# A change to a kernel

A Trainium2 kernel in raw Bass. Each change is traced through the code before it is run; then its result is given, and at the end why.

## The inputs

From the reference program:

~~~python
kernel_name = 'mk_seq_postln_d1_jaxref_r4_0ffbc5'
_drawn_inputs = setup_inputs
def setup_inputs(seed: int=0):
    np.random.seed(seed)
    _w = jnp.asarray
    def _L0_attn_setup():
        import math
        import jax, jax.numpy as jnp
        import numpy as np
        NUM_HEAD = 16
        EMB = 512
        HEAD_DIM = EMB // NUM_HEAD
        B, T = (2, 512)
        def get_slopes(n):
            start = 2 ** (-2 ** (-(math.log2(n) - 3)))
            return np.array([start * start ** i for i in range(n)], dtype=np.float32)
        key = jax.random.key(seed)
        ks = jax.random.split(key, 5)
        x = jax.random.normal(ks[0], (B, T, EMB), jnp.float32)
        def w(k, scale=0.02):
            return jax.random.normal(k, (EMB, EMB), jnp.float32) * scale
        return {'x': x, 'Wq': w(ks[1]), 'bq': jnp.zeros((EMB,), jnp.float32), 'Wk': w(ks[2]), 'bk': jnp.zeros((EMB,), jnp.float32), 'Wv': w(ks[3]), 'bv': jnp.zeros((EMB,), jnp.float32), 'Wo': w(ks[4], scale=0.02 / math.sqrt(24)), 'bo': jnp.zeros((EMB,), jnp.float32)}
    _L0_attn_in = _L0_attn_setup()
    def _L0_ffn_setup():
        import jax, jax.numpy as jnp
        import numpy as np
        D_MODEL = 512
        D_FF = 2048
        N_EXPERTS = 4
        B, S = (2, 512)
        key = jax.random.key(seed)
        ks = jax.random.split(key, 6)
        scale = 0.02
        return {'hidden_states': jax.random.normal(ks[0], (B, S, D_MODEL), dtype=jnp.float32), 'Wr': jax.random.normal(ks[1], (D_MODEL, N_EXPERTS), dtype=jnp.float32) * scale, 'br': jnp.zeros((N_EXPERTS,), dtype=jnp.float32), 'Wg': jax.random.normal(ks[2], (N_EXPERTS, D_MODEL, D_FF), dtype=jnp.float32) * scale, 'Wu': jax.random.normal(ks[3], (N_EXPERTS, D_MODEL, D_FF), dtype=jnp.float32) * scale, 'Wd': jax.random.normal(ks[4], (N_EXPERTS, D_FF, D_MODEL), dtype=jnp.float32) * scale}
    _L0_ffn_in = _L0_ffn_setup()
    _d = {'L0_attn_x': _L0_attn_in['x'], 'L0_attn_Wq': _L0_attn_in['Wq'], 'L0_attn_bq': _L0_attn_in['bq'], 'L0_attn_Wk': _L0_attn_in['Wk'], 'L0_attn_bk': _L0_attn_in['bk'], 'L0_attn_Wv': _L0_attn_in['Wv'], 'L0_attn_bv': _L0_attn_in['bv'], 'L0_attn_Wo': _L0_attn_in['Wo'], 'L0_attn_bo': _L0_attn_in['bo'], 'L0_ffn_Wr': _L0_ffn_in['Wr'], 'L0_ffn_br': _L0_ffn_in['br'], 'L0_ffn_Wg': _L0_ffn_in['Wg'], 'L0_ffn_Wu': _L0_ffn_in['Wu'], 'L0_ffn_Wd': _L0_ffn_in['Wd']}
    _x0 = _d['L0_attn_x']
    _d['L0_attn_x'] = jax.random.normal(jax.random.fold_in(jax.random.key(seed), 1), (4, 512, 512), dtype=_x0.dtype)
    del _x0
    return _d
def setup_inputs(seed=0):
    import zlib
    import numpy as np
    out = dict(_drawn_inputs(seed))
    spreads = {'L0_attn_bq': (0.0, 0.8),
     'L0_attn_bk': (0.0, 0.8),
     'L0_attn_bv': (0.0, 0.8),
     'L0_attn_bo': (0.0, 0.1),
     'L0_ffn_br': (0.0, 0.394)}
    factors = {'L0_attn_Wq': 8.0, 'L0_attn_Wk': 8.0, 'L0_attn_Wv': 4.601, 'L0_attn_Wo': 3.733}
    for name, (base, spread) in spreads.items():
        noise = np.random.default_rng([zlib.crc32(name.encode()), seed]).standard_normal(out[name].shape)
        drawn = base * np.exp(spread * noise) if base else spread * noise
        out[name] = jnp.asarray(drawn.astype(out[name].dtype))
    for name, factor in factors.items():
        out[name] = (out[name] * factor).astype(out[name].dtype)
    return out
~~~

## The kernel

This version passes the check below. Parts that the changes do not touch are left out, as marked.

~~~python
import math
from collections import deque
from contextlib import ExitStack
import numpy as np
import concourse.bass as bass
from concourse import mybir
F32 = mybir.dt.float32
F32R = mybir.dt.float32r
I32 = mybir.dt.int32
U32 = mybir.dt.uint32
ALU = mybir.AluOpType
ACT = mybir.ActivationFunctionType
AX_X = mybir.AxisListType.X
P = 128
NB, SEQ, D = 4, 512, 512
NH = 16
HD = D // NH
GH = P // HD
KT = D // P
QT = SEQ // P
NG = NB * (NH // GH)
GPB = NH // GH
NT = NB * QT
NE, FF = 4, 2048
NS = NT + NE - 1
NC = FF // P
ROW = D + 4
TRASH = 4095
EPS = 1e-5
MASKED = -1e30
C_FULL, C_SLOT, C_TOKEN, C_QSCALE = 0, NT, NT + NS, NT + NS + NT
N_SMALL = C_QSCALE + KT
class Signal:
    def __init__(self, ctx, nc, name):
        self.sem = ctx.enter_context(nc.semaphore(name))
        self.value = 0
class Lane:
    def __init__(self):
        self.steps = []
        self.waited = {}
    def wait(self, *tickets):
        for signal, value in tickets:
            if self.waited.get(signal, 0) < value:
                self.waited[signal] = value
                self.steps.append(lambda eng, s=signal.sem, v=value: eng.wait_ge(s, v))
    def run(self, make, signal=None, by=1):
        if signal is None:
            self.steps.append(make)
            return None
        self.steps.append(lambda eng: make(eng).then_inc(signal.sem, by))
        signal.value += by
        return (signal, signal.value)
    def emit(self, eng):
        for step in self.steps:
            step(eng)
class Map:
    def __init__(self, nc, at):
        self.nc, self.at = nc, (at + 31) // 32 * 32
    def put(self, name, shape, dtype):
        t = self.nc.alloc_sbuf_tensor_at(name, shape, dtype, offset=self.at)
        self.at += (4 * int(np.prod(shape[1:])) + 31) // 32 * 32
        return t
def slopes():
    start = 2 ** (-2 ** (-(math.log2(NH) - 3)))
    return [float(np.float32(start * start ** i)) for i in range(NH)]
def build(nc, x, Wq, bq, Wk, bk, Wv, bv, Wo, bo, Wr, br, Wg, Wu, Wd,
          c_ident, c_dist, c_before, c_small, c_qscale, out):
    SLOPE = slopes()
    xs_dram = nc.dram_tensor("xs_scratch", (NS * P, ROW), F32, kind="Internal").ap()
# ... lines 70 to 72 left out
    with ExitStack() as ctx:
        ctx.enter_context(nc.allow_non_contiguous_dma(reason="small vectors laid across partitions"))
        def signal(name):
            return Signal(ctx, nc, name)
        banks = [ctx.enter_context(nc.psum_tensor(f"bank{i}", [P, 512], F32)) for i in range(8)]
        pe, act, dve, pool, sp = (Lane() for _ in range(5))
        base = nc._sbuf_addr_for_side("left")
        keep = Map(nc, base)
        ident = keep.put("ident", [P, P], F32)
        small = keep.put("small", [P, N_SMALL], F32)
        logits = keep.put("logits", [P, NT, NE], F32)
# ... lines 84 to 90 left out
        mhalf = keep.put("mhalf", [P, 1], F32)
        x1_map = Map(nc, keep.at)
        x1 = x1_map.put("x1", [P, NT, ROW], F32)
        w_raw = Map(nc, keep.at).put("w_raw", [P, 4, KT, D], F32)
        p1 = Map(nc, x1_map.at)
        WK, WQ, WV, WO = range(4)
        w_hi = p1.put("w_hi", [P, 4, KT, D], F32R)
        w_lo = p1.put("w_lo", [P, 4, KT, D], F32R)
        dist = p1.put("dist", [P, SEQ], F32)
        x_tok = p1.put("x_tok", [P, 2, QT, D], F32)
        xT_hi = p1.put("xT_hi", [P, KT, SEQ], F32R)
        xT_lo = p1.put("xT_lo", [P, KT, SEQ], F32R)
        qk_hi = p1.put("qk_hi", [P, 2, 2, SEQ], F32R)
        qk_lo = p1.put("qk_lo", [P, 2, 2, SEQ], F32R)
        vT = p1.put("vT", [P, SEQ], F32)
        v = p1.put("v", [P, 2, QT, GH, 2 * HD], F32R)
        route = Map(nc, p1.at).put("route", [P, 12, NT, NE], F32)
        scores = p1.put("scores", [P, 2, SEQ], F32)
        probs = p1.put("probs", [P, 2, SEQ], F32)
        pT_hi = p1.put("pT_hi", [P, 2, SEQ], F32R)
        pT_lo = p1.put("pT_lo", [P, 2, SEQ], F32R)
        o_tok = p1.put("o_tok", [P, 2, QT, D], F32)
        oT_hi = p1.put("oT_hi", [P, KT, P], F32R)
        oT_lo = p1.put("oT_lo", [P, KT, P], F32R)
        res = p1.put("res", [P, D], F32)
        x1T = p1.put("x1T", [P, KT, P], F32)
        bo_row = p1.put("bo_row", [P, D], F32)
        pv_hi = p1.put("pv_hi", [P, 2, GH, HD], F32)
        pv_sum = p1.put("pv_sum", [P, 2, GH, HD], F32)
        bias_col = p1.put("bias_col", [P, 3, GPB], F32)
        wr = p1.put("wr", [P, KT, NE], F32)
        br_row = p1.put("br_row", [P, NE], F32)
        neg_max = p1.put("neg_max", [P, 4], F32)
        row_sum = p1.put("row_sum", [P, 2, GH], F32)
        row_inv = p1.put("row_inv", [P, 2, GH], F32)
        qscale = p1.put("qscale", [P, D], F32)
        before = p1.put("before", [P, P], F32)
        ones = p1.put("ones", [P, P], F32)
        filler_row = p1.put("filler_row", [P, ROW], F32)
        assert p1.at <= nc._sbuf_addr_for_side("right"), p1.at
        s_x = [signal(f"x_loaded{i}") for i in range(2)]
        s_w = [signal(f"w_loaded{i}") for i in range(4)]
        s_const, s_const2 = signal("constants_loaded"), signal("late_constants_loaded")
        s_fill = signal("scratch_prefilled")
        s_pool = signal("pool_setup")
        s_whi, s_wlo = signal("w_hi_done"), signal("w_lo_done")
        s_scores, s_biased, s_exp = signal("scores_done"), signal("biased_done"), signal("exp_done")
        s_pT, s_pThi, s_pTlo = signal("pT_done"), signal("pT_hi_done"), signal("pT_lo_done")
        s_pv, s_pvhi, s_pvsum, s_o = signal("pv_done"), signal("pv_hi_copied"), signal("pv_summed"), signal("o_done")
        s_inv = signal("row_inverse_done")
        s_side = signal("side_products_done")
        s_side_act, s_side_dve, s_side_pool = signal("side_act"), signal("side_dve"), signal("side_pool")
        s_route = signal("route_dve")
        T = {}
        def load(dst, src, sig, lane=sp):
            return lane.run(lambda e: e.dma_start(dst, src), sig, 16)
        def load_x(b):
            return load(x_tok[:, b % 2, :, :], x_rows[b], s_x[b % 2])
        T["x", 0] = load_x(0)
        for t, src in ((ident[:, :], c_ident), (small[:, :], c_small)):
            load(t, src, s_const)
        for n, vec in enumerate((bk, bq, bv)):
# ... lines 153 to 164 left out
        pool.run(lambda e: e.memset(ones[:, :], 1.0), s_pool)
        T["zero"] = pool.run(lambda e: e.memset(filler_row[:, :], 0.0), s_pool)
        pool.wait(T["zero"])
        T["fill"] = pool.run(lambda e: e.memset(filler_row[:, D + 1:D + 2], float(TRASH)), s_pool)
        pool.wait(T["const2"])
        T["bq"] = pool.run(lambda e: e.tensor_tensor(bias_col[:, 1, :], bias_col[:, 1, :],
# ... lines 171 to 176 left out
        for s in range(NS):
            T["scratch"] = load(xs_rows[:, s, :], filler_row[:, :], s_fill)
        def split_weight(n, hi_lane, lo_lane, need):
            hi_lane.wait(need)
            if hi_lane is act:
                T["whi", n] = act.run(lambda e: e.activation(w_hi[:, n, :, :], w_raw[:, n, :, :], ACT.Copy), s_whi)
            else:
                T["whi", n] = pool.run(lambda e: e.tensor_copy(w_hi[:, n, :, :], w_raw[:, n, :, :]), s_pool)
            lo_lane.wait(T["whi", n], need)
            sig = s_wlo if lo_lane is dve else s_pool
            T["wlo", n] = lo_lane.run(lambda e: e.tensor_tensor(
                w_lo[:, n, :, :], w_raw[:, n, :, :], w_hi[:, n, :, :].bitcast(F32), ALU.subtract), sig)
# ... lines 189 to 191 left out
        def flush():
            for job, bank, done in side["after"]:
                side["free"][bank] = job["read"](side_banks[bank], done)
                side["later"].extend(job.get("later", []))
            side["after"] = []
        def flush_later(n=None):
            while side["later"] and (n is None or n > 0):
                side["later"].popleft()()
                n = None if n is None else n - 1
        def ticket(*key):
            key = key if len(key) > 1 else key[0]
            if key not in T:
                flush()
            if key not in T:
                flush_later()
            return T[key]
        def side_work(budget):
            while budget > 0 and (side["left"] or queue):
                if not side["left"]:
                    job = queue.popleft()
                    bank = side["n"] % 2
                    side["n"] += 1
                    if any(b == bank for _, b, _ in side["after"]):
                        flush()
                    pe.wait(*side["free"][bank])
                    pe.wait(*[ticket(*k) for k in job["need"]])
                    side.update(job=job, bank=bank, left=list(job["matmuls"]))
                cost, make = side["left"].pop(0)
                bank = side["bank"]
                last = not side["left"]
                done = pe.run(lambda e, m=make, t=side_banks[bank]: m(e, t), s_side if last else None)
                budget -= cost
                if last:
                    T[side["job"]["name"]] = done
                    side["after"].append((side["job"], bank, done))
        def queued_cost():
            return sum(c for c, _ in side["left"]) + sum(c for j in queue for c, _ in j["matmuls"])
        def transposes(src):
            return [(53, lambda e, t, j=j: e.transpose(t[:, j * P:(j + 1) * P], src(j), ident[:, :]))
                    for j in range(4)]
        def hi_lo_products(st_hi, st_lo, mv_hi, mv_lo, ns):
            steps = [(a, b, k) for k in range(KT) for a, b in ((st_hi, mv_hi), (st_lo, mv_hi), (st_hi, mv_lo))]
            return [(ns, lambda e, t, a=a, b=b, k=k, n=n: e.matmul(t[:, :], a(k), b(k), start=(n == 0),
                                                                   stop=(n == len(steps) - 1)))
                    for n, (a, b, k) in enumerate(steps)]
        def split_read(hi, lo, key, hi_wait, lo_wait):
            def read(bank, done):
                act.wait(done, *hi_wait())
                T[key + ("hi",)] = a = act.run(lambda e: e.activation(hi, bank[:, :], ACT.Copy), s_side_act)
                dve.wait(a, *lo_wait())
                T[key + ("lo",)] = b = dve.run(lambda e: e.tensor_tensor(lo, bank[:, :], hi.bitcast(F32),
                                                                         ALU.subtract), s_side_dve)
                return [a, b]
            return read
        def xT_job(b, k):
            free = (lambda: [T["VT", b * GPB - 1]]) if b else (lambda: [])
            return {"name": ("xT", b, k), "need": [("x", b), ("const",)],
                    "matmuls": transposes(lambda j: x_tok[:, b % 2, j, k * P:(k + 1) * P]),
                    "read": split_read(xT_hi[:, k, :], xT_lo[:, k, :], ("xT", b, k), free, free)}
        def project_job(kind, g):
# ... lines 252 to 255 left out
            def read(bank, done):
                if kind == "VT":
                    act.wait(done, *([T["V", g - 1]] if g else []))
                    T["vT", g] = a = act.run(lambda e: e.activation(vT[:, :], bank[:, :], ACT.Identity, bias=bias),
                                             s_side_act)
# ... lines 261 to 274 left out
        def v_job(g):
            def read(bank, done):
                src = bank[:, :].rearrange("p (j h d) -> p j h d", j=QT, h=GH)
                hi, lo = v[:, g % 2, :, :, 0:HD], v[:, g % 2, :, :, HD:2 * HD]
                free = [T["pv_group", g - 2]] if g >= 2 else []
                act.wait(done, *free)
                a = act.run(lambda e: e.activation(hi, src, ACT.Copy), s_side_act)
                dve.wait(a, *free)
                T["v", g] = d = dve.run(lambda e: e.tensor_tensor(lo, src, hi.bitcast(F32), ALU.subtract), s_side_dve)
                return [a, d]
            return {"name": ("V", g), "need": [("vT", g)],
                    "matmuls": transposes(lambda j: vT[:, j * P:(j + 1) * P]), "read": read}
        def oT_job(t):
            b, i = divmod(t, QT)
            free = (lambda: [T["OP", t - 1]]) if t else (lambda: [])
            return {"name": ("OT", t), "need": [("o", b * GPB + m, i) for m in range(GPB)],
                    "matmuls": transposes(lambda k: o_tok[:, b % 2, i, k * P:(k + 1) * P]),
                    "read": split_read(oT_hi[:, :, :].rearrange("p k n -> p (k n)"),
                                       oT_lo[:, :, :].rearrange("p k n -> p (k n)"), ("OT", t), free, free)}
        def layer_norm(src, dst, slot, sig, free=()):
            def moments():
                dve.wait(T["ln_in", slot])
                a = dve.run(lambda e: e.bn_stats(stats[:, slot % 2, :], src), sig)
                dve.wait(a)
                a = dve.run(lambda e: e.bn_aggr(mv[:, slot % 2, :], stats[:, slot % 2, :]), sig)
                pool.wait(a)
                a = pool.run(lambda e: e.tensor_scalar(rstd[:, slot % 2, 0:1], mv[:, slot % 2, 1:2], EPS, None,
                                                       ALU.add), s_side_pool)
                pool.wait(a, T["mhalf"])
                T["rstd", slot] = pool.run(lambda e: e.tensor_tensor(rstd[:, slot % 2, 1:2], rstd[:, slot % 2, 0:1],
                                                                     mhalf[:, :], ALU.pow), s_side_pool)
            def normalise():
                dve.wait(T["rstd", slot], *free)
                T["ln", slot] = dve.run(lambda e: e.tensor_scalar(
                    dst, src, mv[:, slot % 2, 0:1], rstd[:, slot % 2, 1:2], ALU.subtract, ALU.mult), sig)
# ... lines 310 to 313 left out
            def read(bank, done):
                dve.wait(done, T["x+bo", b])
                T["ln_in", t] = T["res", t] = a = dve.run(lambda e: e.tensor_tensor(
                    res[:, :], bank[:, :], x_tok[:, b % 2, i, :], ALU.add), s_side_dve)
                return [a]
# ... lines 319 to 324 left out
        def x1T_job(t):
            def read(bank, done):
                act.wait(done, *([T["logit", t - 1]] if t else []))
                T["x1T", t] = a = act.run(lambda e: e.activation(x1T[:, :, :].rearrange("p k n -> p (k n)"),
                                                                 bank[:, :], ACT.Copy), s_side_act)
                return [a]
            return {"name": ("x1t", t), "need": [("ln", t)],
                    "matmuls": transposes(lambda k: x1[:, t, k * P:(k + 1) * P]), "read": read}
        def logit_job(t):
            def read(bank, done):
                dve.wait(done)
                T["logits", t] = a = dve.run(lambda e: e.tensor_tensor(logits[:, t, :], bank[:, 0:NE], br_row[:, :],
                                                                       ALU.add), s_side_dve)
                return [a]
            return {"name": ("logit", t), "need": [("x1T", t)],
                    "matmuls": [(107, lambda e, bank, k=k: e.matmul(bank[:, 0:NE], x1T[:, k, :], wr[:, k, :],
                                                                    start=(k == 0), stop=(k == KT - 1)))
                                for k in range(KT)], "read": read}
        units = [(g, i, h) for g in range(NG) for i in range(QT) for h in range(GH)]
        def unit_scores(u):
            g, i, h = units[u]
            rows, width = slice(h * HD, (h + 1) * HD), (i + 1) * P
            bank = banks[u % 2]
            pe.wait(ticket("Q", g, "lo"), ticket("K", g, "lo"))
            if u >= 2:
                pe.wait(T["biased", u - 2])
            q, k = slice(i * P, (i + 1) * P), slice(0, width)
            for n, (a, c) in enumerate(((qk_hi, qk_hi), (qk_lo, qk_hi), (qk_hi, qk_lo))):
                T["s", u] = pe.run(lambda e, n=n, a=a, c=c: e.matmul(
                    bank[:, 0:width], a[rows, g % 2, 1, q], c[rows, g % 2, 0, k], start=(n == 0), stop=(n == 2)),
                    s_scores if n == 2 else None)
            if i == QT - 1 and h == GH - 1:
                T["scores", g] = T["s", u]
            dve.wait(T["s", u], T["const2"])
            if u >= 2:
                dve.wait(T["exp", u - 2])
            T["biased", u] = dve.run(lambda e: e.tensor_tensor_reduce(
                out=scores[:, u % 2, 0:width], in0=bank[:, 0:width], in1=dist[:, SEQ - width:SEQ],
                scale=-SLOPE[(g % GPB) * GH + h], scalar=3e38, op0=ALU.add, op1=ALU.min,
                accum_out=neg_max[:, u % 4:u % 4 + 1]), s_biased)
            act.wait(T["biased", u])
            if u >= 2:
                act.wait(T["pT", u - 2])
            q2 = (g * QT + i) % 2
            if h == 0 and g * QT + i >= 2:
                act.wait(T["inv", g * QT + i - 2])
            T["exp", u] = act.run(lambda e: e.activation(
                probs[:, u % 2, 0:width], scores[:, u % 2, 0:width], ACT.Exp, scale=-1.0,
                bias=neg_max[:, u % 4:u % 4 + 1], accum_out=row_sum[:, q2, h:h + 1]), s_exp)
        def unit_transpose(u):
            g, i, h = units[u]
            width = (i + 1) * P
            bank = banks[2 + u % 2]
            pe.wait(T["exp", u])
            if u >= 2:
                pe.wait(T["pThi", u - 2], T["pTlo", u - 2])
            for j in range(i + 1):
                T["pT", u] = pe.run(lambda e, j=j: e.transpose(
                    bank[:, j * P:(j + 1) * P], probs[:, u % 2, j * P:(j + 1) * P], ident[:, :]),
                    s_pT if j == i else None)
            hi, lo = pT_hi[:, u % 2, 0:width], pT_lo[:, u % 2, 0:width]
            free = [T["pv", u - 2]] if u >= 2 else []
            act.wait(T["pT", u], *free)
            T["pThi", u] = act.run(lambda e: e.activation(hi, bank[:, 0:width], ACT.Copy), s_pThi)
            dve.wait(T["pThi", u], *free)
            T["pTlo", u] = dve.run(lambda e: e.tensor_tensor(lo, bank[:, 0:width], hi.bitcast(F32),
                                                             ALU.subtract), s_pTlo)
        def unit_values(u):
            g, i, h = units[u]
            qi = g * QT + i
            bank = banks[4 + qi % 2]
            pe.wait(T["pTlo", u], ticket("v", g))
            if h == 0 and qi >= 2:
                pe.wait(T["pvsum", qi - 2])
            for j in range(i + 1):
                blk = slice(j * P, (j + 1) * P)
                pe.run(lambda e, j=j, blk=blk: e.matmul(
                    bank[:, h * 2 * HD:(h + 1) * 2 * HD], pT_hi[:, u % 2, blk], v[:, g % 2, j, h, :],
                    start=(j == 0), stop=False))
                T["pv", u] = pe.run(lambda e, j=j, blk=blk: e.matmul(
                    bank[:, h * 2 * HD:h * 2 * HD + HD], pT_lo[:, u % 2, blk], v[:, g % 2, j, h, 0:HD],
                    start=False, stop=(j == i)), s_pv if j == i else None)
            if i == QT - 1 and h == GH - 1:
                T["pv_group", g] = T["pv", u]
            if h < GH - 1:
                return
            parts = bank[:, 0:2 * P].rearrange("p (h s d) -> p h s d", h=GH, s=2)
            act.wait(T["pv", u])
            if qi >= 2:
                act.wait(T["pvsum", qi - 2])
            T["pvhi", qi] = act.run(lambda e: e.activation(pv_hi[:, qi % 2, :, :], parts[:, :, 0, :], ACT.Copy), s_pvhi)
            dve.wait(T["exp", u])
            if qi >= 2:
                dve.wait(T["o", (qi - 2) // QT, (qi - 2) % QT])
            T["inv", qi] = dve.run(lambda e: e.reciprocal(row_inv[:, qi % 2, :], row_sum[:, qi % 2, :]), s_inv)
            dve.wait(T["pvhi", qi])
            T["pvsum", qi] = dve.run(lambda e: e.tensor_tensor(pv_sum[:, qi % 2, :, :], parts[:, :, 1, :],
                                                               pv_hi[:, qi % 2, :, :], ALU.add), s_pvsum)
            b, m = divmod(g, GPB)
            pool.wait(T["pvsum", qi], T["inv", qi])
            if b >= 2:
                pool.wait(ticket("OT", (b - 2) * QT + i))
            T["o", g, i] = pool.run(lambda e: e.tensor_tensor(
                o_tok[:, b % 2, i, m * P:(m + 1) * P].rearrange("p (h d) -> p h d", h=GH), pv_sum[:, qi % 2, :, :],
                row_inv[:, qi % 2, :].unsqueeze(2).to_broadcast([P, GH, HD]), ALU.mult), s_o)
        split_weight(WK, act, dve, T["w", WK])
        for k in range(KT):
            queue.append(xT_job(0, k))
        side_work(1e9)
        flush()
        queue.append(project_job("K", 0))
        T["wq_ready"] = T["wq"]
# ... lines 437 to 446 left out
        def add_bias_to_x(b):
            pool.wait(*[T["xT", b, k] for k in range(KT)])
            for j in range(QT):
                T["x+bo", b] = pool.run(lambda e, j=j: e.tensor_tensor(
                    x_tok[:, b % 2, j, :], x_tok[:, b % 2, j, :], bo_row[:, :], ALU.add), s_side_pool)
            if b + 1 < NB and b >= 1:
                pass
        add_bias_to_x(0)
        lazy = deque()
        for u in range(len(units) + 2):
            if u < len(units):
                g, i, h = units[u]
                step = i * GH + h
                if step == 0:
                    side_work(1e9 if queue else 0)
                    if g + 1 < NG:
                        for kind in ("K", "Q", "VT"):
                            queue.append(project_job(kind, g + 1))
                        queue.append(v_job(g + 1))
                        if (g + 2) % GPB == 0 and g + 2 < NG:
                            b = (g + 2) // GPB
                            for k in range(KT):
                                queue.append(xT_job(b, k))
                    if g % GPB == 0 and g:
                        b = g // GPB - 1
                        lazy.extend(range(b * QT, (b + 1) * QT))
                if lazy and step % 8 == 4:
                    t = lazy.popleft()
                    queue.extend((oT_job(t), o_project_job(t), x1T_job(t), logit_job(t)))
                unit_scores(u)
            if 1 <= u <= len(units):
                unit_transpose(u - 1)
            flush()
            flush_later(2)
            if u < len(units):
                side_work(queued_cost() / (GH * QT - step))
            if u >= 2:
                unit_values(u - 2)
            if u < len(units) and step == GH * QT - 1:
                if g % GPB == 2 and g // GPB + 1 < NB:
                    b = g // GPB + 1
                    side_work(1e9)
                    flush()
                    add_bias_to_x(b)
                if g % GPB == 1 and g // GPB >= 1 and g // GPB + 1 < NB:
                    b = g // GPB + 1
                    if b >= 2:
                        sp.wait(ticket("res", (b - 2) * QT + QT - 1))
                        T["x", b] = load_x(b)
        lazy.extend(range(NT - QT, NT))
        while lazy:
            t = lazy.popleft()
            queue.extend((oT_job(t), o_project_job(t), x1T_job(t), logit_job(t)))
        side_work(1e9)
        flush()
        flush_later()
        def rt(n):
            return route[:, n, :, :]
        def r_op(make, *waits):
            dve.wait(*waits)
            t = dve.run(make, s_route)
            dve.wait(t)
            return t
        EQ, DIFF, EXPD, HOT, FREE_, RANK, TOT, SCAN_A, SCAN_B, POS, TILES, TMP = range(12)
# ... lines 511 to 525 left out
        pe.wait(T["hot"])
        pe.run(lambda e: e.matmul(banks[0][:, 0:NT * NE], before[:, :], hot, start=True, stop=True))
        T["rank"] = pe.run(lambda e: e.matmul(banks[1][:, 0:NT * NE], ones[:, :], hot, start=True, stop=True), s_side)
        bank_te = [banks[n][:, 0:NT * NE].rearrange("p (t e) -> p t e", e=NE) for n in range(2)]
        r_op(lambda e: e.tensor_copy(rt(TOT), bank_te[1]), T["rank"])
        r_op(lambda e: e.tensor_copy(rt(SCAN_A), bank_te[1]))
# ... lines 532 to 553 left out
        r_op(lambda e: e.tensor_reduce(past_sum, past, AX_X, ALU.add))
        T["slot_expert"] = r_op(lambda e: e.tensor_scalar(slot_expert[:, :], past_sum, float(2 * P), None, ALU.mult))
        r_op(lambda e: e.tensor_tensor(rt(POS), rt(src), rt(TOT), ALU.subtract))
        r_op(lambda e: e.tensor_tensor(rt(POS), rt(POS), bank_te[0], ALU.add))
# ... lines 558 to 561 left out
        r_op(lambda e: e.tensor_reduce(route[:, TMP, :, 1], rt(EXPD), AX_X, ALU.add))
        r_op(lambda e: e.reciprocal(x1[:, :, D], route[:, TMP, :, 1]))
        T["rows_ready"] = r_op(lambda e: e.tensor_copy(x1[:, :, D + 1], small[:, C_TOKEN:C_TOKEN + NT]))
        r_op(lambda e: e.memset(x1[:, :, D + 2:D + 4], 0.0))
        s_scatter = signal("rows_scattered")
        pool.wait(T["position"], (s_route, s_route.value), T["scratch"])
        for t in range(NT):
            T["scattered"] = pool.run(lambda e, t=t: e.indirect_dma_start(
                out=xs_dram, out_offset=bass.IndirectOffsetOnAxis(ap=position[:, t:t + 1].bitcast(U32), axis=0),
                in_=x1[:, t, :], in_offset=None, bounds_check=NS * P - 1, oob_is_err=False), s_scatter, 16)
        p2 = Map(nc, x1_map.at)
        y = p2.put("y", [P, NS, D], F32)
        xsT_hi = p2.put("xsT_hi", [P, NS, KT, P], F32R)
        xsT_lo = p2.put("xsT_lo", [P, NS, KT, P], F32R)
        up_w = [[p2.put(f"up_{part}{k}", [P, NE, 2 * P], F32R) for k in range(KT)] for part in ("hi", "lo")]
        down_w = [p2.put(f"down_{part}", [P, NE, D], F32R) for part in ("hi", "lo")]
        NUPS = 2
        up_raw = p2.put("up_raw", [P, NUPS, KT, 2, P], F32)
        assert p2.at <= nc._sbuf_addr_for_side("right"), p2.at
        p3 = Map(nc, keep.at)
        hT_hi = p3.put("hT_hi", [P, NS, P], F32R)
        hT_lo = p3.put("hT_lo", [P, NS, P], F32R)
        silu = p3.put("silu", [P, 2, 2, P], F32)
        h_tok = p3.put("h_tok", [P, 2, 2, P], F32)
        NDS = 4
        down_raw = p3.put("down_raw", [P, NDS, D], F32)
        assert p3.at <= x1_map.at
        LN_BUFS = 4
        fin = Map(nc, up_raw_at := p2.at - 4 * NUPS * KT * 2 * P)
        out_rows_sb = [fin.put(f"out_row{n}", [P, D], F32) for n in range(LN_BUFS)]
        fin2 = Map(nc, p3.at - 4 * NDS * D)
        xs_back = [fin2.put(f"xs_back{n}", [P, D], F32) for n in range(NDS)]
        s_upraw = [signal(f"up_raw_loaded{n}") for n in range(NUPS)]
        s_downraw = [signal(f"down_raw_loaded{n}") for n in range(NDS)]
        s_rows = [signal(f"rows_loaded{n}") for n in range(5)]
        s_meta = signal("meta_loaded")
        s_token = signal("token_numbers")
        s_upw_hi, s_upw_lo = signal("up_hi"), signal("up_lo")
        s_dw_hi, s_dw_lo = signal("down_hi"), signal("down_lo")
        s_xsT, s_xsT_hi, s_xsT_lo = signal("xsT"), signal("xsT_hi_done"), signal("xsT_lo_done")
        s_up, s_silu, s_h, s_hT, s_hThi, s_hTlo = (signal(n) for n in (
            "up_products", "silu_done", "h_done", "hT_done", "hT_hi_done", "hT_lo_done"))
        s_down, s_y = signal("down_products"), signal("y_added")
        s_fin, s_rstd, s_back = signal("final_dve"), signal("final_pool"), [signal(f"xs_back{n}") for n in range(NDS)]
        s_out = [signal(f"out_written{n}") for n in range(LN_BUFS)]
        phase1_done = [T["mx"]]
        route_done = (s_route, s_route.value)
        def load_up(c, e):
            n = (c * NE + e) % NUPS
            sp.wait(*phase1_done, route_done)
            if c * NE + e >= NUPS:
                prev = c * NE + e - NUPS
                sp.wait(T["uphi", prev], T["uplo", prev])
            cols = slice(c * P, (c + 1) * P)
            for half, W in enumerate((Wg, Wu)):
                T["upraw", c * NE + e] = load(up_raw[:, n, :, half, :],
                                              W[e].rearrange("(k p) f -> p k f", p=P)[:, :, cols], s_upraw[n])
        def split_up(c, e):
            n = (c * NE + e) % NUPS
            idx = c * NE + e
            free = [T["up_chunk", c - 1]] if c else []
            for k in range(KT):
                src = up_raw[:, n, k, :, :].rearrange("p g f -> p (g f)")
                act.wait(T["upraw", idx], *free)
                T["uphi", idx] = act.run(lambda e_, k=k, src=src: e_.activation(up_w[0][k][:, e, :], src, ACT.Copy),
                                         s_upw_hi)
                lane, sig = dve, s_upw_lo
                lane.wait(T["uphi", idx], T["upraw", idx], *free)
                T["uplo", idx] = lane.run(lambda e_, k=k, src=src: e_.tensor_tensor(
                    up_w[1][k][:, e, :], src, up_w[0][k][:, e, :].bitcast(F32), ALU.subtract), sig)
        def load_down(c, e):
            idx = c * NE + e
            n = idx % NDS
            sp.wait(*phase1_done, T["scattered"])
            if idx >= NDS:
                sp.wait(T["dhi", idx - NDS], T["dlo", idx - NDS])
            T["draw", idx] = load(down_raw[:, n, :], Wd[e, c * P:(c + 1) * P, :], s_downraw[n])
        def split_down(c, e):
            idx = c * NE + e
            src = down_raw[:, idx % NDS, :]
            free = [T["down_chunk", c - 1]] if c else []
            act.wait(T["draw", idx], *free)
            T["dhi", idx] = act.run(lambda e_: e_.activation(down_w[0][:, e, :], src, ACT.Copy), s_dw_hi)
            dve.wait(T["dhi", idx], T["draw", idx], *free)
            T["dlo", idx] = dve.run(lambda e_: e_.tensor_tensor(down_w[1][:, e, :], src,
                                                                down_w[0][:, e, :].bitcast(F32), ALU.subtract), s_dw_lo)
        act.wait(*phase1_done, route_done)
# ... lines 649 to 653 left out
        for n, s0 in enumerate(range(0, NS, 4)):
            s1 = min(s0 + 4, NS)
            T["rows", n] = load(y[:, s0:s1, :], xs_rows[:, s0:s1, 0:D], s_rows[n])
        T["meta"] = load(meta[:, :, :], xs_rows[:, :, D:ROW], s_meta)
        for e in range(NE):
            split_up(0, e)
# ... lines 660 to 663 left out
        def split_rows(s):
            bank = banks[4 + s % 2]
            pe.wait(T["rows", s // 4])
            if s >= 2:
                pe.wait(T["xsTlo", s - 2])
            for k in range(KT):
                T["xsT", s] = pe.run(lambda e, k=k: e.transpose(bank[:, k * P:(k + 1) * P], y[:, s, k * P:(k + 1) * P],
                                                                ident[:, :]), s_xsT if k == KT - 1 else None)
            hi = xsT_hi[:, s, :, :].rearrange("p k n -> p (k n)")
            lo = xsT_lo[:, s, :, :].rearrange("p k n -> p (k n)")
            act.wait(T["xsT", s])
            T["xsThi", s] = act.run(lambda e: e.activation(hi, bank[:, :], ACT.Copy), s_xsT_hi)
            dve.wait(T["xsThi", s])
            T["xsTlo", s] = dve.run(lambda e: e.tensor_tensor(lo, bank[:, :], hi.bitcast(F32), ALU.subtract), s_xsT_lo)
        pairs = [tuple(s for s in (s0, s0 + 1) if s < NS) for s0 in range(0, NS, 2)]
        U_BANKS, T_BANKS, D_BANKS = (0, 1, 7), (2, 3), (4, 5, 6)
        count_u = {"pair": 0, "down": 0}
        registers, at = {}, {}
        def load_offset(eng, s):
            registers[s] = eng.alloc_register(f"slot{s}_expert")
            eng.load(registers[s], slot_expert[0:1, s:s + 1])
        def take_offset(eng, s, times):
            at[0] = eng.snap(registers[s], min_val=0, max_val=(NE - 1) * 2 * P) * times
        def up_pair(c, pr):
            idx = c * len(pairs) + pr
            slots = pairs[pr]
            bank = banks[U_BANKS[idx % 3]]
            if idx >= 3:
                pe.wait(T["h", idx - 3])
            for n, s in enumerate(slots):
                if c == 0:
                    split_rows(s)
                    pe.wait(T["xsTlo", s])
                    pe.run(lambda e, s=s: load_offset(e, s))
                pe.run(lambda e, s=s: take_offset(e, s, 1))
                seq = [(a, w, k) for k in range(KT) for a, w in ((xsT_hi, 0), (xsT_lo, 0), (xsT_hi, 1))]
                for q, (a, w, k) in enumerate(seq):
                    last = q == len(seq) - 1
                    T["up", idx] = pe.run(lambda e, s=s, n=n, q=q, a=a, w=w, k=k, last=last: e.matmul(
                        bank[:, n * 2 * P:(n + 1) * 2 * P], a[:, s, k, :],
                        up_w[w][k][:, :, :].rearrange("p a f -> p (a f)")[:, bass.ds(at[0], 2 * P)],
                        start=(q == 0), stop=last), s_up if last and n == len(slots) - 1 else None)
            m = len(slots)
            gu = bank[:, 0:m * 2 * P].rearrange("p (s g f) -> p s g f", s=m, g=2)
            act.wait(T["up", idx])
# ... lines 709 to 714 left out
            T["h", idx] = dve.run(lambda e: e.tensor_tensor(h_tok[:, idx % 2, 0:m, :], gu[:, :, 1, :],
                                                            silu[:, idx % 2, 0:m, :], ALU.mult), s_h)
        def transpose_pair(c, pr):
            idx = c * len(pairs) + pr
            slots = pairs[pr]
            m = len(slots)
            bank = banks[T_BANKS[idx % 2]]
            pe.wait(T["h", idx])
            if idx >= 2:
                pe.wait(T["hTlo", idx - 2])
            for n in range(m):
                T["hT", idx] = pe.run(lambda e, n=n: e.transpose(bank[:, n * P:(n + 1) * P], h_tok[:, idx % 2, n, :],
                                                                 ident[:, :]), s_hT if n == m - 1 else None)
            hi = hT_hi[:, slots[0]:slots[0] + m, :].rearrange("p s f -> p (s f)")
            lo = hT_lo[:, slots[0]:slots[0] + m, :].rearrange("p s f -> p (s f)")
            free = [T["down_chunk", c - 1]] if c else []
            act.wait(T["hT", idx], *free)
            T["hThi", idx] = act.run(lambda e: e.activation(hi, bank[:, 0:m * P], ACT.Copy), s_hThi)
            dve.wait(T["hThi", idx], *free)
            T["hTlo", idx] = dve.run(lambda e: e.tensor_tensor(lo, bank[:, 0:m * P], hi.bitcast(F32), ALU.subtract), s_hTlo)
        def down_slot(c, s):
            idx = c * NS + s
            bank = banks[D_BANKS[idx % 3]]
            pe.wait(T["hTlo", c * len(pairs) + s // 2])
            if idx >= 3:
                pe.wait(T["y", idx - 3])
            pe.run(lambda e: take_offset(e, s, D // (2 * P)))
            for q, (a, w) in enumerate(((hT_hi, 0), (hT_lo, 0), (hT_hi, 1))):
                T["down", idx] = pe.run(lambda e, q=q, a=a, w=w: e.matmul(
                    bank[:, :], a[:, s, :], down_w[w][:, :, :].rearrange("p a f -> p (a f)")[:, bass.ds(at[0], D)],
                    start=(q == 0), stop=(q == 2)), s_down if q == 2 else None)
            dve.wait(T["down", idx])
            if c == 0:
                T["y", idx] = dve.run(lambda e: e.tensor_copy(y[:, s, :], bank[:, :]), s_y)
            else:
                dve.wait(T["y", idx - NS])
                T["y", idx] = dve.run(lambda e: e.tensor_tensor(y[:, s, :], bank[:, :], y[:, s, :], ALU.add), s_y)
        def final_moments(s):
            nb = s % NDS
            sp.wait(*[T["dlo", NC * NE - 1]])
            if s >= NDS:
                sp.wait(T["res2", s - NDS])
            T["back", s] = load(xs_back[nb][:, :], xs_rows[:, s, 0:D], s_back[nb])
            dve.wait(T["back", s], T["y", (NC - 1) * NS + s], T["meta"])
            T["res2", s] = dve.run(lambda e: e.scalar_tensor_tensor(
                y[:, s, :], y[:, s, :], meta[:, s, 0:1], xs_back[nb][:, :], ALU.mult, ALU.add), s_fin)
# ... lines 761 to 767 left out
            pool.wait(a)
            a = pool.run(lambda e: e.tensor_scalar(rstd[:, s % 2, 0:1], mv[:, s % 2, 1:2], EPS, None, ALU.add), s_rstd)
            pool.wait(a)
            T["frstd", s] = pool.run(lambda e: e.tensor_tensor(rstd[:, s % 2, 1:2], rstd[:, s % 2, 0:1],
                                                               mhalf[:, :], ALU.pow), s_rstd)
        def final_store(s):
            n = s % LN_BUFS
            dve.wait(T["frstd", s], T["uplo", NC * NE - 1])
            if s >= LN_BUFS:
                dve.wait(T["stored", s - LN_BUFS])
            T["fln", s] = dve.run(lambda e: e.tensor_scalar(
                out_rows_sb[n][:, :], y[:, s, :], mv[:, s % 2, 0:1], rstd[:, s % 2, 1:2], ALU.subtract, ALU.mult), s_fin)
            pool.wait(T["fln", s], T["token"])
            T["stored", s] = pool.run(lambda e: e.indirect_dma_start(
                out=out_rows, out_offset=bass.IndirectOffsetOnAxis(ap=token[:, s:s + 1].bitcast(U32), axis=0),
                in_=out_rows_sb[n][:, :], in_offset=None, bounds_check=NT * P - 1, oob_is_err=False), s_out[n], 16)
        for c in range(NC):
            for pr in range(len(pairs) + 1):
                if pr < len(pairs):
                    up_pair(c, pr)
                if pr >= 1:
# ... lines 789 to 820 left out
_INS = ["x", "Wq", "bq", "Wk", "bk", "Wv", "bv", "Wo", "bo"]
_FFN = ["Wr", "br", "Wg", "Wu", "Wd"]
# ... lines 823 to 839 left out
def kernel(**inputs):
# ... lines 841 to 845 left out
    for name, a in named + list(constants().items()):
        a = np.ascontiguousarray(a)
        arrays[f"in_{name}_dram"] = a
        args.append(nc.dram_tensor(f"in_{name}_dram", a.shape, mybir.dt.from_np(a.dtype), kind="ExternalInput").ap())
    out = nc.dram_tensor("out_dram", (NB, SEQ, D), F32, kind="ExternalOutput").ap()
# ... lines 851 to 854 left out
~~~

## The check

Each version is built for the chip and then run in the instruction-level simulator with its race detector on. The run must end, and the outputs must be finite and agree with the reference within bounds. A version can fail by a data race, a semaphore race, a deadlock, NaN or inf, wrong values, a read of memory that it has not written, or a refusal by the build. The simulator fills memory that was never written with NaN and refuses most reads of bytes that still belong to an earlier tile.

## Change 1, to the kernel above

~~~diff
--- before.py
+++ after.py
@@ -28,6 +28,7 @@
 TRASH = 4095
 EPS = 1e-5
 MASKED = -1e30
+NRS = 4
 C_FULL, C_SLOT, C_TOKEN, C_QSCALE = 0, NT, NT + NS, NT + NS + NT
 N_SMALL = C_QSCALE + KT
 class Signal:
@@ -109,11 +110,13 @@
         probs = p1.put("probs", [P, 2, SEQ], F32)
         pT_hi = p1.put("pT_hi", [P, 2, SEQ], F32R)
         pT_lo = p1.put("pT_lo", [P, 2, SEQ], F32R)
+        filler_row = Map(nc, p1.at).put("filler_row", [P, ROW], F32)
         o_tok = p1.put("o_tok", [P, 2, QT, D], F32)
         oT_hi = p1.put("oT_hi", [P, KT, P], F32R)
         oT_lo = p1.put("oT_lo", [P, KT, P], F32R)
         res = p1.put("res", [P, D], F32)
         x1T = p1.put("x1T", [P, KT, P], F32)
+        pvT = p1.put("pvT", [2 * HD, GH * P], F32)
         bo_row = p1.put("bo_row", [P, D], F32)
         pv_hi = p1.put("pv_hi", [P, 2, GH, HD], F32)
         pv_sum = p1.put("pv_sum", [P, 2, GH, HD], F32)
@@ -121,12 +124,11 @@
         wr = p1.put("wr", [P, KT, NE], F32)
         br_row = p1.put("br_row", [P, NE], F32)
         neg_max = p1.put("neg_max", [P, 4], F32)
-        row_sum = p1.put("row_sum", [P, 2, GH], F32)
+        row_sum = p1.put("row_sum", [P, NRS, GH], F32)
         row_inv = p1.put("row_inv", [P, 2, GH], F32)
         qscale = p1.put("qscale", [P, D], F32)
         before = p1.put("before", [P, P], F32)
         ones = p1.put("ones", [P, P], F32)
-        filler_row = p1.put("filler_row", [P, ROW], F32)
         assert p1.at <= nc._sbuf_addr_for_side("right"), p1.at
         s_x = [signal(f"x_loaded{i}") for i in range(2)]
         s_w = [signal(f"w_loaded{i}") for i in range(4)]
@@ -137,6 +139,7 @@
         s_scores, s_biased, s_exp = signal("scores_done"), signal("biased_done"), signal("exp_done")
         s_pT, s_pThi, s_pTlo = signal("pT_done"), signal("pT_hi_done"), signal("pT_lo_done")
         s_pv, s_pvhi, s_pvsum, s_o = signal("pv_done"), signal("pv_hi_copied"), signal("pv_summed"), signal("o_done")
+        s_pvT, s_back_tr = signal("pvT_copied"), signal("values_transposed")
         s_inv = signal("row_inverse_done")
         s_side = signal("side_products_done")
         s_side_act, s_side_dve, s_side_pool = signal("side_act"), signal("side_dve"), signal("side_pool")
@@ -365,9 +368,10 @@
             act.wait(T["biased", u])
             if u >= 2:
                 act.wait(T["pT", u - 2])
-            q2 = (g * QT + i) % 2
-            if h == 0 and g * QT + i >= 2:
-                act.wait(T["inv", g * QT + i - 2])
+            qi = g * QT + i
+            q2 = qi % NRS
+            if h == 0 and qi >= NRS:
+                act.wait(T["inv", qi - NRS])
             T["exp", u] = act.run(lambda e: e.activation(
                 probs[:, u % 2, 0:width], scores[:, u % 2, 0:width], ACT.Exp, scale=-1.0,
                 bias=neg_max[:, u % 4:u % 4 + 1], accum_out=row_sum[:, q2, h:h + 1]), s_exp)
@@ -392,36 +396,49 @@
         def unit_values(u):
             g, i, h = units[u]
             qi = g * QT + i
-            bank = banks[4 + qi % 2]
+            bank = banks[4]
             pe.wait(T["pTlo", u], ticket("v", g))
-            if h == 0 and qi >= 2:
-                pe.wait(T["pvsum", qi - 2])
+            if h == 0 and qi >= 1:
+                pe.wait(T["pvT", qi - 1])
+            cols = slice(h * P, (h + 1) * P)
             for j in range(i + 1):
                 blk = slice(j * P, (j + 1) * P)
                 pe.run(lambda e, j=j, blk=blk: e.matmul(
-                    bank[:, h * 2 * HD:(h + 1) * 2 * HD], pT_hi[:, u % 2, blk], v[:, g % 2, j, h, :],
-                    start=(j == 0), stop=False))
+                    bank[0:2 * HD, cols], v[:, g % 2, j, h, :], pT_hi[:, u % 2, blk], start=(j == 0), stop=False))
                 T["pv", u] = pe.run(lambda e, j=j, blk=blk: e.matmul(
-                    bank[:, h * 2 * HD:h * 2 * HD + HD], pT_lo[:, u % 2, blk], v[:, g % 2, j, h, 0:HD],
-                    start=False, stop=(j == i)), s_pv if j == i else None)
+                    bank[0:2 * HD, cols], v[:, g % 2, j, h, :], pT_lo[:, u % 2, blk], start=False, stop=(j == i)),
+                    s_pv if j == i else None)
             if i == QT - 1 and h == GH - 1:
                 T["pv_group", g] = T["pv", u]
-            if h < GH - 1:
-                return
+            if h == GH - 1:
+                act.wait(T["pv", u])
+                if qi >= 1:
+                    act.wait(T["back", qi - 1])
+                T["pvT", qi] = act.run(lambda e: e.activation(pvT[:, :], bank[0:2 * HD, :], ACT.Copy), s_pvT)
+        def tile_values(qi):
+            g, i = divmod(qi, QT)
+            bank = banks[5]
+            pe.wait(T["pvT", qi])
+            if qi >= 1:
+                pe.wait(T["pvsum", qi - 1])
+            for h in range(GH):
+                T["back", qi] = pe.run(lambda e, h=h: e.transpose(
+                    bank[:, h * 2 * HD:(h + 1) * 2 * HD], pvT[:, h * P:(h + 1) * P], ident[0:2 * HD, 0:2 * HD]),
+                    s_back_tr if h == GH - 1 else None)
             parts = bank[:, 0:2 * P].rearrange("p (h s d) -> p h s d", h=GH, s=2)
-            act.wait(T["pv", u])
+            act.wait(T["back", qi])
             if qi >= 2:
                 act.wait(T["pvsum", qi - 2])
             T["pvhi", qi] = act.run(lambda e: e.activation(pv_hi[:, qi % 2, :, :], parts[:, :, 0, :], ACT.Copy), s_pvhi)
-            dve.wait(T["exp", u])
+            dve.wait(T["exp", qi * GH + GH - 1])
             if qi >= 2:
                 dve.wait(T["o", (qi - 2) // QT, (qi - 2) % QT])
-            T["inv", qi] = dve.run(lambda e: e.reciprocal(row_inv[:, qi % 2, :], row_sum[:, qi % 2, :]), s_inv)
+            T["inv", qi] = dve.run(lambda e: e.reciprocal(row_inv[:, qi % 2, :], row_sum[:, qi % NRS, :]), s_inv)
             dve.wait(T["pvhi", qi])
             T["pvsum", qi] = dve.run(lambda e: e.tensor_tensor(pv_sum[:, qi % 2, :, :], parts[:, :, 1, :],
                                                                pv_hi[:, qi % 2, :, :], ALU.add), s_pvsum)
             b, m = divmod(g, GPB)
-            pool.wait(T["pvsum", qi], T["inv", qi])
+            pool.wait(T["pvsum", qi], T["inv", qi], T["scratch"])
             if b >= 2:
                 pool.wait(ticket("OT", (b - 2) * QT + i))
             T["o", g, i] = pool.run(lambda e: e.tensor_tensor(
@@ -482,6 +499,8 @@
                 side_work(queued_cost() / (GH * QT - step))
             if u >= 2:
                 unit_values(u - 2)
+                if (u - 2) % GH == 1 and u - 2 >= GH:
+                    tile_values((u - 2) // GH - 1)
             if u < len(units) and step == GH * QT - 1:
                 if g % GPB == 2 and g // GPB + 1 < NB:
                     b = g // GPB + 1
@@ -493,6 +512,7 @@
                     if b >= 2:
                         sp.wait(ticket("res", (b - 2) * QT + QT - 1))
                         T["x", b] = load_x(b)
+        tile_values(len(units) // GH - 1)
         lazy.extend(range(NT - QT, NT))
         while lazy:
             t = lazy.popleft()
@@ -596,6 +616,7 @@
         s_rows = [signal(f"rows_loaded{n}") for n in range(5)]
         s_meta = signal("meta_loaded")
         s_token = signal("token_numbers")
+        s_upw_lo_pool = signal("up_lo_by_pool")
         s_upw_hi, s_upw_lo = signal("up_hi"), signal("up_lo")
         s_dw_hi, s_dw_lo = signal("down_hi"), signal("down_lo")
         s_xsT, s_xsT_hi, s_xsT_lo = signal("xsT"), signal("xsT_hi_done"), signal("xsT_lo_done")
@@ -625,7 +646,7 @@
                 act.wait(T["upraw", idx], *free)
                 T["uphi", idx] = act.run(lambda e_, k=k, src=src: e_.activation(up_w[0][k][:, e, :], src, ACT.Copy),
                                          s_upw_hi)
-                lane, sig = dve, s_upw_lo
+                lane, sig = (dve, s_upw_lo) if e == 0 else (pool, s_upw_lo_pool)
                 lane.wait(T["uphi", idx], T["upraw", idx], *free)
                 T["uplo", idx] = lane.run(lambda e_, k=k, src=src: e_.tensor_tensor(
                     up_w[1][k][:, e, :], src, up_w[0][k][:, e, :].bitcast(F32), ALU.subtract), sig)
~~~

### Trace

1. The diff, in order.
- `NRS = 4`: new constant.
- `filler_row` moves from the end of `p1` to its own `Map` at the offset where `o_tok` starts.
- `pvT` [64, 512] F32 is added after `x1T`.
- `row_sum` goes from 2 to `NRS` slots.
- New semaphores `s_pvT`, `s_back_tr`.
- `unit_scores`: slot `qi % NRS`, wait on `T["inv", qi - NRS]`.
- `unit_values`: bank 4 only, operands swapped, output [64, 128] per head, one ACT copy into `pvT`.
- New `tile_values(qi)`: four transposes into bank 5, then the old evacuation and normalisation; pool also waits `T["scratch"]`.
- Main loop: `tile_values` is called after unit v=u-2 when v%4==1, and once at the end.
- `split_up`: low parts for e=1..3 go to pool on `s_upw_lo_pool`.

2. Space. `ROW` = 516, so `filler_row` took 2064 bytes, rounded to 2080. `pvT` adds 4*512 = 2048. `row_sum` goes from 32 to 64 bytes. The net is 2048 + 32 - 2080 = 0 bytes, so `assert p1.at <= ...` keeps its value.

3. Can `filler_row` be damaged while it aliases `o_tok`? It covers `o_tok[:, 0, 0, :]` and four floats of the next row. It is written by the pool memsets and read by NS = 19 DMAs on `s_fill`, whose last ticket is 304. The only writer of `o_tok` is the pool multiply in `tile_values`, which now runs `pool.wait(T["pvsum", qi], T["inv", qi], T["scratch"])`. 304 is the sum of every increment on that semaphore, so no partial mix of DMAs can meet it. Readers of `o_tok` wait for `("o", ...)`. The wait between fill and DMA issue lies in left-out lines that the diff does not edit. `route` is placed before `scores` and takes 12*16*4*4 = 3072 bytes, under the 4096 of `scores`, so it stays away from `filler_row`.

4. Algebra of the new product. Stationary `v[:, g % 2, j, h, :]` is [128 keys, 64]; moving `pT_hi[:, u % 2, blk]` is [128 keys, 128 queries]. The result is [64, 128 queries], as `bank[0:2 * HD, cols]` expects. Rows 0-31 hold the v-high part and rows 32-63 the v-low part. The pT_lo product now covers both halves, which adds the small low*low term the old code dropped. Both operands are F32R, the output is fp32 at partition 0, and 512 columns fill one bank exactly.

5. Does a head's `start=True` spoil the others? In bank 4, h=0 writes columns 0-127 and h=3 writes 384-511. The Trainium skill (PSUM page) states that `first_mm` clears bits across the bank for the written quadrants but leaves the data. Each head's group ends at `stop=(j == i)` before the next begins. For i=0 the order is hi(start), lo(stop); for i=3 it is eight matmuls with one start. No group is open when another starts.

6. Bank 4 hand-over. qi=0: v=0..3 write; at v=3 ACT waits `T["pv", 3]` and reads all 512 written columns. v=4 has `pe.wait(T["pvT", 0])`. Bank 4 is thus never written during that read. qi=63: v=252 waits `T["pvT", 62]`, emitted at v=251.

7. `pvT` reuse. ACT overwrites it for qi after `act.wait(T["back", qi - 1])`. Does that key exist at trace time? v=5 calls `tile_values(0)`; v=7 asks for `T["back", 0]`. Middle: v=129 calls `tile_values(31)`; v=131 asks for back 31. Last: v=253 calls `tile_values(62)`; v=255 asks for back 62; after the loop comes `tile_values(63)`. All 64 tiles are covered once.

8. Transposes back. Input `pvT[:, h*P:(h+1)*P]` is [64, 128], the identity is [64, 64], the output [128, 64] fp32: legal shapes, with all four in the same row tile. Columns become (h, s, d), matching `parts`. Columns 0-255 are all written and only those are read. Bank 5 is rewritten after `pe.wait(T["pvsum", qi - 1])`, and `pvsum` itself follows `pvhi`, so both readers of bank 5 are finished.

9. Small buffers. `row_sum` slot qi%4 is rewritten after `T["inv", qi - 4]`. inv(n) is emitted in iteration 4n+7; exp for n+4 starts in iteration 4n+16, so the key exists. The reciprocal reads the same `qi % NRS` slot after `T["exp", qi*4+3]`. `pv_hi` waits `pvsum` qi-2; `row_inv` and `pv_sum` wait `T["o"]` of qi-2. The removed `pe.wait(T["pvsum", qi - 2])` guarded the old alternating banks, replaced by steps 6 and 8.

10. Is `T["o"]` now too late for `oT_job`? The last tile of group g-1 is qi=4g-1, emitted in iteration 16g+3. The first `oT_job` for that batch enters the queue at step 4, iteration 16g+4, ahead of its `side_work`. One iteration of margin is enough. The last batch follows `tile_values(63)`. `pv_group` keeps its old place, so `v_job` is unaffected.

11. Deadlock. Every new wait names a ticket already recorded in `T`, and lanes are filled in the same emission order, so no new edge points forward. The pool wait on scratch needs only SP DMAs queued at set-up.

12. Pool split. pool waits `T["uphi", idx]`, `T["upraw", idx]` and `*free`, then writes `up_w[1][k][:, e, :]`, disjoint from DVE's e=0. All operands are SBUF. ACT waited `route_done` before making `uphi`, which covers old `p1` contents. F32R output from pool is a form `split_weight` already has in its `lo_lane` code.

13. Does a PE wait on only the last expert's low ticket miss DVE's e=0? The PE wait is in left-out lines. Suppose it names only idx 4c+3. Pool reached it after idx 4c+2, which waited `upraw` 4c+2; with NUPS=2 that load ran after `sp.wait(T["uphi", prev], T["uplo", prev])`, prev = 4c, the DVE ticket. The chain covers e=0 either way.

14. `out_rows_sb` overlays `up_raw` (4*2048 = 2*4096 bytes). `final_store` waits `T["uplo", NC * NE - 1]`, idx 63, a pool ticket counted after idx 62 on the same semaphore. Idx 60 and 61 were finished before loads 62 and 63. Each low split follows its high split, so ACT's reads are covered as well.

15. Names: `s_back_tr` does not clash with the later `s_back` list. Three extra semaphores are few.

16. Weighing. No fault was found. The riskiest access is the first `o_tok` write over `filler_row`, closed by `pool.wait(..., T["scratch"])`; next is the engine split of `up_w[1]`, closed by the `T["uplo", prev]` chain. What remains is left-out phase-2 code that might lean on the old single lane. The forecast is a pass.

Verdict before the run: it passes the check (chance of passing: 88 in 100).

### Result

The version failed with a data race.

~~~text
RaceCondition: Single-core race (core 0)
READ(up_lo0_103) without proper synchronization with prior op WRITE(up_lo0_103) which is Pool instruction #149, but this READ is only synchronized with Pool instructions through #148.
Prior Instruction I-1015 :  PL TensorTensor wait:S[up_raw_loaded0]>=64 out=[dt.float32r@up_lo0_103_set+512:[[1024, 128], [1, 256]]] in=[dt.float32@up_raw_109_set:[[2048, 128], [1, 256]], dt.float32@up_hi0_99_set+512:[[1024, 128], [1, 256]]] op=AluOpType.subtract  update:S[up_lo_by_pool]++1
Current Instruction I-10371 :  PE Matmult out=[dt.float32@bank7_set:[[512, 128], [1, 256]]] in=[dt.float32r@up_lo0_103_set:R[PE_tmp_10369][[1024, 128], [1, 256]], dt.float32r@xsT_hi_97_set+2048:[[9728, 128], [1, 128]]] start_tensor_calc=False stop_tensor_calc=False tile_size=(128, 128) tile_position=(0, 0) 
~~~

## Trying a fix

The message sets a PE Matmult read of `up_lo0` against Pool #149. That write's offset +512 over 256 columns per expert is e=2, k=0; `up_raw_loaded0` at 64 is idx 2. The read uses bank7 and `xsT_hi`+2048, so c=0, slot 4. PE is covered only through #148, idx 1's last split. No printed line makes PE wait for `uplo`; `up_pair` waits for `T["xsTlo", s]`, a later DVE ticket that covered DVE's splits by program order. The change's `(pool, s_upw_lo_pool)` broke that. Idx 1 likely remains covered through load 3. PE needs Pool's tickets before any dynamic expert read. `up_pair` at `pr == 0` supplies both lanes' tickets for every chunk.

~~~diff
--- before.py
+++ after.py
@@ -712,4 +712,6 @@
             if idx >= 3:
                 pe.wait(T["h", idx - 3])
+            if pr == 0:
+                pe.wait(*[T["uplo", c * NE + e] for e in range(NE)])
             for n, s in enumerate(slots):
                 if c == 0:
~~~

PE now waits for DVE's e=0 and Pool's e=1..3 before a chunk's first product; each low split follows its high split. Chunk 0's tickets exist by then; later ones likely do, since their splits must precede use. The next Pool increments follow `up_chunk`, after this wait, so the count is safe. No space or semaphore is added. A missing ticket key in left-out calls, or another hidden DVE-order assumption, remains the risk. Chance of passing: 87 in 100.

The patched version passed the check.

The pass confirms that Pool's missing tickets were the failing order and that all four keys exist when `pr == 0`; it was not run on a chip. The patch cures the race and keeps the Pool split, giving up any overlap of a chunk's first products with its unfinished low splits. The try guessed, marked likely, at the load 3 chain and at key order in left-out lines. `down_slot` has no printed wait on `dlo`; its splits remain on DVE.

## Why change 1 failed

The rule, from the message and code, is that a read by one engine of what another engine wrote needs a wait chain or a barrier between them; a ticket on another engine's compute instruction, as `xsTlo` here, carries only what that engine did or waited for earlier. Before the change, chunk 0's low splits stood ahead of the `split_rows` subtractions on one lane. A chip is exposed too: the Trainium skill's architecture page says engines synchronise only through semaphores, so PE may read unwritten or stale low weights (not run).

The trace in hindsight. Step 13 went wrong. It asked about DVE's e = 0 and stated "The PE wait is in left-out lines", then supposed a wait on idx 4c+3. The body of `up_pair` is printed from its first line through the last matmul and `act.wait(T["up", idx])`, with no wait on `uplo` in it; the lines left out there come after the matmuls. Listing the `pe.wait` calls, then asking which engine signals each, shows for c = 0 the DVE tickets `xsTlo` and `h` and the DMA ticket `rows`, and no Pool ticket.

Step 12 checked what Pool waits for and which bytes it writes, but not who reads them. Step 16 inherited the error by naming the `T["uplo", prev]` chain as the closing line; in chunk 0 that chain goes through SP to ACT and reaches only e = 0 and e = 1. The patched version adds the wait that step 13 supposed, for all four experts. The recounts in steps 6, 7, 9 and 10 hold.

To carry over. When a producer moves to another engine and semaphore, list every wait on the consumer's lane before its read and check that one reaches the new engine's ticket. A consumer that never names the producer may have been covered only by a later ticket of the old engine.
